# A change to a kernel

A Trainium2 kernel in raw Bass. Each change is traced through the code before it is run; then its result is given, and at the end why.

## The inputs

From the reference program:

~~~python
kernel_name = 'mk_conv_attn_hybrid_d4_conv_nchw512_r4_17d616'
~~~

The reference program's inputs, by name, type and shape:

~~~text
x: float32 [8, 128, 16, 16]
L0_conv_Wb: float32 [16, 128]
L0_conv_Wc: float32 [16, 128]
L0_conv_Wd: float32 [128, 128]
L0_conv_gamma: float32 [1]
L1_conv_W_qkv: float32 [384, 128]
L1_conv_b_qkv: float32 [384]
L1_conv_W_proj: float32 [128, 128]
L1_conv_b_proj: float32 [128]
L2_ffn_Wg: float32 [128, 8]
L2_ffn_W1: float32 [8, 128, 512]
L2_ffn_b1: float32 [8, 512]
L2_ffn_W2: float32 [8, 512, 128]
L2_ffn_b2: float32 [8, 128]
L3_attn_rope_cos: float32 [512, 16]
L3_attn_rope_sin: float32 [512, 16]
L3_attn_W_q: float32 [128, 128]
L3_attn_W_k: float32 [128, 128]
L3_attn_W_v: float32 [128, 128]
L3_attn_W_o: float32 [128, 128]
L3_attn_q_norm_w: float32 [16]
L3_attn_k_norm_w: float32 [16]
L3_ffn_router: float32 [128, 8]
L3_ffn_shared_gate: float32 [128, 64]
L3_ffn_shared_up: float32 [128, 64]
L3_ffn_shared_down: float32 [64, 128]
L3_ffn_W_gate: float32 [8, 128, 64]
L3_ffn_W_up: float32 [8, 128, 64]
L3_ffn_W_down: float32 [8, 64, 128]
~~~

## The kernel

This version passes the check below. Parts that the changes do not touch are left out, as marked.

~~~python
from contextlib import ExitStack
import concourse.bass as bass
from concourse import mybir
from concourse.alu_op_type import AluOpType as ALU
F32 = mybir.dt.float32
BF16 = mybir.dt.bfloat16
I32 = mybir.dt.int32
U32 = mybir.dt.uint32
ACT = mybir.ActivationFunctionType
AX = mybir.AxisListType
P = 128
IMAGES = 8
N = 256
TOKENS = IMAGES * N
GROUPS = 4
W = TOKENS // GROUPS
TILES = W // P
PAIR = W // N
NT = N // P
HEADS, HD = 8, 16
SLOTS = 4
# ... lines 22 to 28 left out
class Signal:
    def __init__(self, sem, per, ahead):
        self.sem, self.per, self.ahead = sem, per, per if ahead else 0
    def after(self, turn, count=None):
        return turn * self.per + self.ahead + (self.per if count is None else count)
    def before(self, turn):
        return turn * self.per + self.ahead
class Chain:
    def __init__(self, eng, sem, idle=None):
        self.eng, self.sem, self.idle, self.count, self.base = eng, sem, idle, 0, 0
    def turn(self, i, steps):
        self.base, self.count = i * steps, 0
    def __call__(self, ins):
# ... lines 42 to 44 left out
        if self.idle is not None:
            self.eng.sem_inc(self.idle, 1)
    def ended(self, steps):
        assert self.count == steps, f"a turn has {self.count} linked steps, not {steps}"
def kernel_body(nc, A, out):
    with ExitStack() as ctx:
        def sb(name, shape, dt=F32):
            return ctx.enter_context(nc.sbuf_tensor(name, shape, dt))
        def sem(name):
            return ctx.enter_context(nc.semaphore(name))
        def signal(name, per, ahead=False):
            return Signal(nc.alloc_semaphore(name=name), per, ahead)
        def over(signals):
            nc.clear_and_free_semaphores([s.sem for s in signals])
            nc.all_engine_barrier()
        bank = [ctx.enter_context(nc.psum_tensor(f"bank{k}", [P, 512], F32)) for k in range(8)]
        R = sb("R", [P, TOKENS])
        XN_C = sb("XN_C", [P, TOKENS])
        XN_T = sb("XN_T", [P, TOKENS])
        R_C = sb("R_C", [P, TOKENS])
        ident = sb("ident", [P, P])
        ones = sb("ones", [P, P])
        identb = sb("identb", [P, P], BF16)
        bandb = sb("bandb", [P, 2, KEYS], BF16)
        band = sb("band", [P, 2, KEYS])
        groups4 = sb("groups4", [P, P])
        wraw = sb("wraw", [P, 7, P])
        WbcT = sb("WbcT", [P, 48])
        WdT = sb("WdT", [P, P])
        Wqk1 = sb("Wqk1", [P, 2, P])
        WvT = sb("WvT", [P, P])
        Wp_raw = sb("Wp_raw", [P, 2, P])
        Wp1 = sb("Wp1", [P, 2, P])
        bqk = sb("bqk", [P, 2])
        bias_rows = sb("bias_rows", [P, P])
        bv_all = sb("bv_all", [P, P])
        bp_all = sb("bp_all", [P, P])
        gamma_all = sb("gamma_all", [P, 1])
        Wg = sb("Wg", [P, EXPERTS])
        W1 = sb("W1", [P, EXPERTS, FF])
        W2 = sb("W2", [P, FT, P])
        b1 = sb("b1", [P, FT])
        b2two = sb("b2two", [P, 1])
        Wqkv3 = sb("Wqkv3", [P, 3 * P])
        Wo3 = sb("Wo3", [P, 2, P])
# ... lines 90 to 99 left out
        Sdown = sb("Sdown", [EH, P])
        rows_f = sb("rows_f", [3 * EXPERTS, EXPERTS, EH])
        iota_i = sb("iota_i", [P, EXPERTS], I32)
        iota8 = sb("iota8", [P, EXPERTS])
        expert_rows = sb("expert_rows", [3 * EXPERTS, EXPERTS * EH], BF16)
        xs = sb("xs", [P, W])
        v_s = sb("v_s", [P, TILES, P])
        xT_s = sb("xT_s", [P, W])
        E_s = sb("E_s", [P, SLOTS, NT, N])
        ET_s = sb("ET_s", [P, SLOTS, 2, N])
        negmax = sb("negmax", [P, PAIR, HEADS, NT])
        rowsum = sb("rowsum", [P, PAIR, HEADS, NT])
        rinv = sb("rinv", [P, PAIR, HEADS, NT])
        o_raw = sb("o_raw", [P, 2, N])
        rx = sb("rx", [P, NT, 2, P])
        shift = sb("shift", [P, TILES])
        oT = sb("oT", [P, 2, N])
        q_s = o_raw[0:16, :, :].rearrange("p f n -> p (f n)")
        k_s = oT[0:16, :, :].rearrange("p f n -> p (f n)")
        r_s = sb("r_s", [P, W])
        xn_s = sb("xn_s", [P, W])
        stats = sb("stats", [P, TILES, 6])
        mv = sb("mv", [P, TILES, 2])
        mm_s = sb("mm_s", [P, PAIR, 2])
        gm = sb("gm", [P, PAIR, 2])
        var = sb("var", [P, 2 * TILES * 2 * HEADS])
        rstd = sb("rstd", [P, 2 * TILES * 2 * HEADS])
        ntmp = sb("ntmp", [P, 2 * TILES * 2 * HEADS])
        top2 = sb("top2", [P, TOKENS // P, 8])
        gate = sb("gate", [P, 5, TOKENS // P])
        y_s = sb("y_s", [P, W])
        idle = sem("idle")
        X = A["x"].rearrange("b c h w -> c b (h w)")
        OUT = out.rearrange("b c h w -> c b (h w)")
        def hold(eng):
            eng.sem_inc(idle, 1)
# ... lines 136 to 169 left out
                link(nc.vector.tensor_scalar(var[:, a:a + n], mv[:, a:a + n, 1], eps, None, ALU.add))
            elif k < NORM:
                newton_step(nc.vector, link, k - 3, rstd[:, a:a + n], var[:, a:a + n], ntmp[:, a:a + n])
            else:
                for t in tiles:
                    ins = nc.vector.tensor_scalar(xn_s[:, t * P:(t + 1) * P], r_s[:, t * P:(t + 1) * P],
                                                  mv[:, t, 0:1], rstd[:, t:t + 1], ALU.subtract, ALU.mult)
                ins.then_inc(done.sem, 1)
        NORM = 3 + RSQRT
        w_raw, w_c, w_l2, w_l3, w_pads = (sem(n) for n in (
            "w_raw_loaded", "w_conv_loaded", "w_layer2_loaded", "w_layer3_loaded", "pads_zero"))
        s_ident, s_wT, s_prep = sem("ident_ready"), sem("weights_turned"), sem("prep_steps")
        s_prep_p, s_zero, s_wp = sem("pool_prep_steps"), sem("raw_rows_zero"), sem("proj_columns_placed")
        x_in = [signal(f"l0_x_in{b}", 16) for b in range(PAIR)]
        with nc.Block() as block:
            @block.sync
            def _(sp):
                sp.wait_ge(s_zero, 2)
                sp.dma_start(wraw[0:16, 0, :], A["L0_conv_Wb"]).then_inc(w_raw, 16)
                sp.dma_start(wraw[32:48, 0, :], A["L0_conv_Wc"]).then_inc(w_raw, 16)
                sp.dma_start(wraw[:, 1, :], A["L0_conv_Wd"]).then_inc(w_raw, 16)
                sp.dma_start(wraw[:, 2:5, :], A["L1_conv_W_qkv"].rearrange("(k o) c -> o k c", k=3)).then_inc(w_raw, 16)
                sp.dma_start(wraw[:, 5, :], A["L1_conv_W_proj"]).then_inc(w_raw, 16)
                sp.dma_start(wraw[0:FT, 6, :], A["L2_ffn_b1"].rearrange("e (q f) -> (e q) f", f=P)).then_inc(w_raw, 16)
                sp.dma_start(wraw[32:32 + EXPERTS, 6, :], A["L2_ffn_b2"]).then_inc(w_raw, 16)
                for kind in range(2):
                    sp.dma_start(wraw[64 + kind:65 + kind, 6, :], A["L1_conv_b_qkv"][None, kind * P:(kind + 1) * P]).then_inc(w_raw, 16)
                sp.dma_start(gamma_all[:, :], A["L0_conv_gamma"][None, :].broadcast_to([P, 1])).then_inc(w_c, 16)
                sp.dma_start(bv_all[:, :], A["L1_conv_b_qkv"][None, 2 * P:3 * P].broadcast_to([P, P])).then_inc(w_c, 16)
                sp.dma_start(bp_all[:, :], A["L1_conv_b_proj"][None, :].broadcast_to([P, P])).then_inc(w_c, 16)
                for b in range(PAIR):
                    sp.dma_start(xs[:, b * N:(b + 1) * N], X[:, b, :]).then_inc(x_in[b].sem, 16)
            @block.gpsimd
            def _(pool):
                link = Chain(pool, s_prep_p)
                nc.gpsimd.memset(wraw[:, 0, :], 0.0).then_inc(s_zero, 1)
                nc.gpsimd.memset(wraw[:, 6, :], 0.0).then_inc(s_zero, 1)
                link(nc.gpsimd.memset(ones[:, :], 1.0))
                nc.gpsimd.affine_select(out=ident[:, :], in_=ones[:, :], compare_op=ALU.is_equal, fill=0.0,
                                        base=0, pattern=[[-1, P]], channel_multiplier=1).then_inc(s_ident, 1)
                link(nc.gpsimd.memset(groups4[:, :], 0.25))
                v = groups4[:, :].rearrange("p (g d) -> p g d", d=4)
                link(nc.gpsimd.affine_select(out=v, in_=v, compare_op=ALU.is_ge, fill=0.0, base=0,
                                             pattern=[[-4, P // 4], [0, 4]], channel_multiplier=1))
                link(nc.gpsimd.affine_select(out=v, in_=v, compare_op=ALU.is_ge, fill=0.0, base=3,
                                             pattern=[[4, P // 4], [0, 4]], channel_multiplier=-1))
                link(nc.gpsimd.memset(band[:, :, :], 0.0))
                link(nc.gpsimd.affine_select(out=band[:, :, :], in_=band[:, :, :], compare_op=ALU.is_ge, fill=NO_KEY,
                                             base=WIN, pattern=[[0, 2], [-1, KEYS]], channel_multiplier=1))
                link(nc.gpsimd.affine_select(out=band[:, :, :], in_=band[:, :, :], compare_op=ALU.is_gt, fill=NO_KEY,
                                             base=0, pattern=[[0, 2], [1, KEYS]], channel_multiplier=-1))
                link(nc.gpsimd.memset(band[:, 0, 0:WIN], NO_KEY))
                link(nc.gpsimd.tensor_copy(bandb[:, :, :], band[:, :, :]))
                link(nc.gpsimd.tensor_copy(identb[:, :], ident[:, :]))
                link(nc.gpsimd.memset(rows_f[:, :, :], 0.0))
                for part in range(3):
                    link(nc.gpsimd.affine_select(out=rows_f[:, :, :], in_=rows_f[:, :, :], compare_op=ALU.not_equal, fill=1.0,
                                                 base=-part * EXPERTS, pattern=[[-1, EXPERTS], [0, EH]], channel_multiplier=1))
                link(nc.gpsimd.tensor_copy(expert_rows[:, :], rows_f[:, :, :].rearrange("p e f -> p (e f)")))
                link(nc.gpsimd.iota(iota_i[:, :], pattern=[[1, EXPERTS]], base=0, channel_multiplier=0))
                link(nc.gpsimd.tensor_copy(iota8[:, :], iota_i[:, :]))
            @block.tensor
            def _(pe):
                pe.wait_ge(s_ident, 1)
                pe.wait_ge(w_raw, 9 * 16)
                pe.wait_ge(s_zero, 2)
                for n in range(5):
                    nc.tensor.transpose(bank[n][:, 0:P], wraw[:, n, :], ident[:, :]).then_inc(s_wT, 1)
                nc.tensor.transpose(bank[6][:, 0:P], wraw[:, 6, :], ident[:, :]).then_inc(s_wT, 1)
                pe.wait_ge(s_wp, 1)
                nc.tensor.transpose(bank[6][:, P:2 * P], bias_rows[:, :], ident[:, :]).then_inc(s_wT, 1)
                for half in range(2):
                    nc.tensor.transpose(bank[5][:, half * P:(half + 1) * P], Wp_raw[:, half, :], ident[:, :]).then_inc(s_wT, 1)
            @block.vector
            def _(dve):
                link = Chain(dve, s_prep)
                nc.vector.memset(Wo3[:, :, :], 0.0).then_inc(w_pads, 1)
                link(nc.vector.memset(Wp_raw[:, :, :], 0.0))
                dve.wait_ge(w_raw, 9 * 16)
                link(nc.vector.tensor_copy(bias_rows[:, :].rearrange("p (d h) -> p h d", h=HEADS),
                                           wraw[:, 6, :].rearrange("p (h d) -> p h d", d=HD)))
                nc.vector.tensor_copy(Wp_raw[:, :, :].rearrange("p f (j r) -> p (f j) r", r=32)[:, :, 0:HD],
                                      wraw[:, 5, :].rearrange("p (g d) -> p g d", d=HD)).then_inc(s_wp, 1)
                dve.wait_ge(s_wT, 9)
                nc.vector.tensor_copy(WbcT[:, :], bank[0][:, 0:48])
                nc.vector.tensor_copy(WdT[:, :], bank[1][:, 0:P])
                for kind in range(2):
                    nc.vector.tensor_copy(Wqk1[:, kind, :].rearrange("p (d h) -> p h d", h=HEADS),
                                          bank[2 + kind][:, 0:P].rearrange("p (h d) -> p h d", d=HD))
                nc.vector.tensor_copy(WvT[:, :], bank[4][:, 0:P])
                nc.vector.tensor_copy(Wp1[:, :, :].rearrange("p f c -> p (f c)"), bank[5][:, 0:2 * P])
                nc.vector.tensor_copy(b1[:, :], bank[6][:, 0:FT])
                nc.vector.tensor_scalar(bqk[:, 0:1], bank[6][:, P + 64:P + 65], HD ** -0.5, None, ALU.mult)
                nc.vector.tensor_copy(bqk[:, 1:2], bank[6][:, P + 65:P + 66])
                link(nc.vector.tensor_reduce(b2two[:, :], bank[6][:, FT:FT + EXPERTS], AX.X, ALU.add))
                link(nc.vector.tensor_scalar(b2two[:, :], b2two[:, :], 2.0, None, ALU.mult))
        def is_image(i, n):
            return not isinstance(i, int) or i * PAIR + n >= 0
        def image_turns(eng, steps):
            for i in range(2):
                for s in range(PAIR):
                    steps(i, s, True)
            with eng.Fori(2, GROUPS) as i:
                for s in range(PAIR):
                    steps(i, s, True)
            for s in range(3):
                steps(GROUPS, s, False)
        ps_q, ps_d = signal("l0_qk", PAIR), signal("l0_d", PAIR, True)
        a_q, a_d = signal("l0_qk_stored", PAIR), signal("l0_xT_and_d_stored", PAIR)
        s_S, s_nm, s_E = signal("l0_scores", PAIR), signal("l0_negmax", PAIR), signal("l0_exp", PAIR)
        s_ET, s_ETs, s_O = signal("l0_ET", PAIR), signal("l0_ET_stored", PAIR), signal("l0_O", PAIR)
        s_r, s_kept, s_rc, s_mm, s_gm, s_rs, s_done = (signal("l0_" + n, PAIR) for n in (
            "r", "r_kept", "r_c", "moments", "group_moments", "rstd", "done"))
        s_norm_w = sem("norm_w_scaled")
        s_link, s_ri, s_st = sem("l0_steps"), sem("l0_rinv"), sem("l0_stat_steps")
        with nc.Block() as block:
            @block.sync
            def _(sp):
                with sp.Fori(1, GROUPS) as i:
                    for b in range(PAIR):
                        sp.wait_ge(ps_d.sem, ps_d.after(i, b - 1))
                        sp.dma_start(xs[:, b * N:(b + 1) * N], X[:, bass.ds(i * PAIR + b, 1), :].rearrange("c o n -> c (o n)")).then_inc(x_in[b].sem, 16)
                sp.wait_ge(w_pads, 1)
                sp.dma_start(rope[:, 0, :, :], A["L3_attn_rope_cos"][0:N, :].rearrange("(t p) d -> p t d", p=P)).then_inc(w_l3, 16)
                sp.dma_start(rope[:, 1, :, :], A["L3_attn_rope_sin"][0:N, :].rearrange("(t p) d -> p t d", p=P)).then_inc(w_l3, 16)
                sp.dma_start(norm_w[:, 0, :], A["L3_attn_q_norm_w"][None, :].broadcast_to([P, HD])).then_inc(w_l3, 16)
                sp.dma_start(norm_w[:, 1, :], A["L3_attn_k_norm_w"][None, :].broadcast_to([P, HD])).then_inc(w_l3, 16)
                sp.dma_start(Wg[:, :], A["L2_ffn_Wg"]).then_inc(w_l2, 16)
                sp.dma_start(W1[:, :, :], A["L2_ffn_W1"].rearrange("e d f -> d e f")).then_inc(w_l2, 16)
                sp.dma_start(W2[:, :, :], A["L2_ffn_W2"].rearrange("e (q f) c -> f (e q) c", f=P)).then_inc(w_l2, 16)
                for n, name in enumerate(("L3_attn_W_q", "L3_attn_W_k", "L3_attn_W_v")):
                    sp.dma_start(Wqkv3[:, n * P:(n + 1) * P], A[name]).then_inc(w_l2, 16)
                for h in range(HEADS):
                    sp.dma_start(Wo3[32 * (h % SLOTS):32 * (h % SLOTS) + HD, h // SLOTS, :],
                                 A["L3_attn_W_o"][h * HD:(h + 1) * HD, :]).then_inc(w_l2, 16)
                sp.dma_start(router[:, :], A["L3_ffn_router"]).then_inc(w_l2, 16)
                sp.dma_start(Wgate[:, :, :], A["L3_ffn_W_gate"].rearrange("e d f -> d e f")).then_inc(w_l2, 16)
                sp.dma_start(Wup[:, :, :], A["L3_ffn_W_up"].rearrange("e d f -> d e f")).then_inc(w_l2, 16)
                sp.dma_start(Wdown[:, :, :], A["L3_ffn_W_down"].rearrange("(q e) f c -> (e f) q c", e=2)).then_inc(w_l2, 16)
                sp.dma_start(Sgate[:, :], A["L3_ffn_shared_gate"]).then_inc(w_l2, 16)
                sp.dma_start(Sup[:, :], A["L3_ffn_shared_up"]).then_inc(w_l2, 16)
                sp.dma_start(Sdown[:, :], A["L3_ffn_shared_down"]).then_inc(w_l2, 16)
            @block.tensor
            def _(pe):
                pe.sem_inc(ps_d.sem, ps_d.ahead)
                def steps(i, s, new):
                    n = s - 1
                    b = n % PAIR
                    if is_image(i, n) and (new or n < 0):
                        pe.wait_ge(s_E.sem, s_E.after(i, n + 1))
                        for t in range(NT):
                            for kt in range(NT):
                                ins = nc.tensor.transpose(bank[3][:, kt * N + t * P:kt * N + (t + 1) * P],
                                                          E_s[:, b, t, kt * P:(kt + 1) * P], ident[:, :])
                        ins.then_inc(s_ET.sem, 1)
                    if new:
                        pe.wait_ge(x_in[s].sem, x_in[s].after(i))
                        if is_image(i, s - 1):
                            pe.wait_ge(a_d.sem, a_d.after(i, s))
                        for t in range(NT):
                            a = s * N + t * P
                            nc.tensor.transpose(bank[0][:, t * P:(t + 1) * P], xs[:, a:a + P], ident[:, :])
                        nc.tensor.matmul(bank[1][0:48, 0:N], WbcT[:, :], xs[:, s * N:(s + 1) * N],
                                         start=True, stop=True).then_inc(ps_q.sem, 1)
                        for t in range(NT):
                            a = s * N + t * P
                            ins = nc.tensor.matmul(bank[0][:, N + t * P:N + (t + 1) * P], xs[:, a:a + P], WdT[:, :],
                                                   start=True, stop=True)
                        ins.then_inc(ps_d.sem, 1)
                    n = s - 3
                    if is_image(i, n) and (new or n < 0):
                        pe.wait_ge(s_mm.sem, s_mm.after(i, n + 1))
                        if is_image(i, n - 1):
                            pe.wait_ge(s_rs.sem, s_rs.after(i, n))
                        nc.tensor.matmul(bank[7][:, 0:2], groups4[:, :], mm_s[:, n % PAIR, :],
                                         start=True, stop=True).then_inc(s_gm.sem, 1)
                    n = s - 1
                    if is_image(i, n) and (new or n < 0):
                        pe.wait_ge(s_ETs.sem, s_ETs.after(i, n + 1))
                        pe.wait_ge(a_d.sem, a_d.after(i, n + 1))
                        if is_image(i, n - 1):
                            pe.wait_ge(s_r.sem, s_r.after(i, n))
                        for t in range(NT):
                            for kt in range(NT):
                                ins = nc.tensor.matmul(bank[4][:, t * P:(t + 1) * P], ET_s[:, b, kt, t * P:(t + 1) * P],
                                                       v_s[:, b * NT + kt, :], start=(kt == 0), stop=(kt == NT - 1))
                        ins.then_inc(s_O.sem, 1)
                    if new:
                        pe.wait_ge(a_q.sem, a_q.after(i, s + 1))
                        for t in range(NT):
                            ins = nc.tensor.matmul(bank[2][:, t * N:(t + 1) * N], q_s[:, s * N + t * P:s * N + (t + 1) * P],
                                                   k_s[:, s * N:(s + 1) * N], start=True, stop=True)
                        ins.then_inc(s_S.sem, 1)
                    if is_image(i, s - 2) and (new or s < 2):
                        n = s - 2
                        pe.wait_ge(s_r.sem, s_r.after(i, n + 1))
                        if is_image(i, n - 2):
                            pe.wait_ge(s_done.sem, s_done.after(i, n - 1))
                        for t in range(NT):
                            a = n % PAIR * N + t * P
                            ins = nc.tensor.transpose(bank[5 + n % PAIR][:, t * P:(t + 1) * P], r_s[:, a:a + P], ident[:, :])
                        ins.then_inc(s_rc.sem, 1)
                image_turns(pe, steps)
            @block.scalar
            def _(act):
                def steps(i, s, new):
                    at = slice(s % PAIR * N, (s % PAIR + 1) * N)
                    if new:
                        if is_image(i, s - 2):
                            act.wait_ge(s_r.sem, s_r.after(i, s - 1))
                        act.wait_ge(ps_q.sem, ps_q.after(i, s + 1))
                        nc.scalar.copy(q_s[:, at], bank[1][0:16, 0:N])
                        nc.scalar.copy(k_s[:, at], bank[1][32:48, 0:N]).then_inc(a_q.sem, 1)
                        act.wait_ge(ps_d.sem, ps_d.after(i, s + 1))
                        nc.scalar.copy(xT_s[:, at], bank[0][:, 0:N])
                        nc.scalar.copy(v_s[:, s * NT:(s + 1) * NT, :].rearrange("p t c -> p (t c)"), bank[0][:, N:2 * N]).then_inc(a_d.sem, 1)
                        act.wait_ge(s_nm.sem, s_nm.after(i, s + 1))
                        if is_image(i, s - 2):
                            act.wait_ge(s_ET.sem, s_ET.after(i, s - 1))
                        for t in range(NT):
                            ins = nc.scalar.activation(E_s[:, s, t, :], bank[2][:, t * N:(t + 1) * N], ACT.Exp,
                                                       bias=negmax[:, s, 0, t:t + 1], accum_out=rowsum[:, s, 0, t:t + 1])
                        ins.then_inc(s_E.sem, 1)
                    n = s - 3
                    b = n % PAIR
                    if is_image(i, n) and (new or n < 0):
                        act.wait_ge(s_rs.sem, s_rs.after(i, n + 1))
                        hold(act)
                        nc.scalar.activation(XN_C[:, bass.ds(i * W + n * N, N)], bank[5 + b][:, 0:N], ACT.Identity,
                                             bias=shift[:, b:b + 1], scale=rstd[:, b:b + 1]).then_inc(s_done.sem, 1)
                image_turns(act, steps)
            @block.vector
            def _(dve):
                link = Chain(dve, s_link)
                STEPS = RSQRT + 3
                def steps(i, s, new):
# ... lines 406 to 426 left out
                    if new:
                        dve.wait_ge(s_S.sem, s_S.after(i, s + 1))
                        nc.vector.tensor_reduce(negmax[:, s, 0, :], bank[2][:, :].rearrange("p (t k) -> p t k", t=NT),
                                                AX.X, ALU.max, negate=True).then_inc(s_nm.sem, 1)
# ... lines 431 to 475 left out
        over([ps_q, ps_d, a_q, a_d, s_S, s_nm, s_E, s_ET, s_ETs, s_O, s_r, s_kept, s_rc, s_mm, s_gm, s_rs, s_done])
# ... lines 477 to 500 left out
        xs_in = [signal(f"l1_xs_in{b}", 16) for b in range(2)]
        p_q, p_v, a_qk, v_st = signal("l1_qk", 2 * 2), signal("l1_v", 2, True), signal("l1_qk_stored", 2, True), signal("l1_v_stored", 2, True)
        s_c1, s_r1, s_c2, s_c3 = (signal("l1_part1", 2), signal("l1_rest1", 2), signal("l1_part2", 2),
                                  signal("l1_part3", 2, True))
        s_out = [signal(f"l1_parts_in_dram{b}", 6 * 16, True) for b in range(2)]
        s_vpad = sem("v_pads_set")
        qk_in = [signal(f"l1_stack_in{b}", STACK_DMAS * 16) for b in range(PAIR)]
        with nc.Block() as block:
            @block.sync
            def _(sp):
                for b in range(2):
                    sp.sem_inc(s_out[b].sem, s_out[b].ahead)
# ... lines 513 to 529 left out
            def _(pe):
                pe.sem_inc(p_v.sem, p_v.ahead)
# ... lines 532 to 544 left out
            def _(act):
                act.sem_inc(a_qk.sem, a_qk.ahead)
                with act.Fori(0, GROUPS // 2) as i:
                    for b in range(2):
# ... lines 549 to 556 left out
                        nc.scalar.copy(parts[:, b, 0, :, :], qk_f[:, b, :, :]).then_inc(s_c1.sem, 1)
                    for b in range(2):
                        act.wait_ge(s_r1.sem, s_r1.after(i, b + 1))
                        nc.scalar.copy(parts[:, b, 1, :, :], qk_f[:, b, :, :]).then_inc(s_c2.sem, 1)
            @block.vector
            def _(dve):
                dve.sem_inc(s_c3.sem, s_c3.ahead)
                dve.sem_inc(v_st.sem, v_st.ahead)
# ... lines 565 to 567 left out
                        nc.vector.tensor_tensor(vall[:, bass.ds((i * 2 + b) * W, W)].rearrange("p (t c) -> p t c", c=P),
                                                bank[3 * b + 2][:, :].rearrange("p (t c) -> p t c", c=P),
                                                bv_all[:, None, :].broadcast_to([P, TILES, P]), ALU.add).then_inc(v_st.sem, 1)
                        dve.wait_ge(s_c1.sem, s_c1.after(i, b + 1))
                        nc.vector.tensor_tensor(qk_f[:, b, :, :], qk_f[:, b, :, :], parts[:, b, 0, :, :], ALU.subtract).then_inc(s_r1.sem, 1)
                    for b in range(2):
                        dve.wait_ge(s_c2.sem, s_c2.after(i, b + 1))
                        nc.vector.tensor_tensor(parts[:, b, 2, :, :], qk_f[:, b, :, :], parts[:, b, 1, :, :], ALU.subtract).then_inc(s_c3.sem, 1)
            @block.gpsimd
            def _(pool):
                nc.gpsimd.memset(v_pad[:, :, :, :, :], 0.0).then_inc(s_vpad, 1)
                pool.wait_ge(s_vpad, 1)
        prep1.close()
        UNITS = PAIR * HEADS
        ET_LAG, PV_LAG = 2, 3
        ON_ACT = 8
        def exists(i, n):
            return n >= 0 or not (isinstance(i, int) and i == 0)
        INVERT, STORE, SPREAD, SCALE, PROJECT, ADD, NORMALISE, TURN = 2, 3, 4, 5, 6, 7, 4, 5
        def all_turns(eng, steps):
            for s in range(UNITS):
                steps(0, s, True)
            with eng.Fori(1, GROUPS) as i:
                for s in range(UNITS):
                    steps(i, s, True)
            for s in range(HEADS + TURN + 1):
                steps(GROUPS, s, False)
        def attention(name, windowed, Wp, qk_in):
            s_v = signal(name + "_v_padded", PAIR)
            s_S, s_nm, s_E = signal(name + "_scores", UNITS, True), signal(name + "_negmax", UNITS), signal(name + "_exp", UNITS)
            s_ET, s_PV = signal(name + "_ET", UNITS), signal(name + "_PV", UNITS, True)
            s_ETs, s_ETa = signal(name + "_ET_stored", UNITS - UNITS // ON_ACT), signal(name + "_ET_stored_act", UNITS // ON_ACT)
            s_o, s_rx, s_rT, s_oT, s_y = (signal(name + "_o", PAIR), signal(name + "_rinv_spread", PAIR), signal(name + "_rinvT", PAIR),
                                          signal(name + "_oT", PAIR), signal(name + "_y", PAIR))
            s_ri, s_mv, s_rs = signal(name + "_rinv", PAIR), signal(name + "_moments", PAIR), signal(name + "_rstd", PAIR)
            s_xn, s_xT, s_kept, s_done = (signal(name + "_xn", PAIR), signal(name + "_xnT", PAIR), signal(name + "_xn_kept", PAIR, True),
                                          signal(name + "_done", PAIR))
# ... lines 605 to 610 left out
            with nc.Block() as block:
                @block.sync
                def _(sp):
                    read_stack(sp, bass.ds(1, 1), 1, qk_in[1])
                    with sp.Fori(1, GROUPS) as i:
                        for b in range(PAIR):
                            sp.wait_ge(s_S.sem, s_S.after(i, (b - 1) * HEADS))
                            read_stack(sp, bass.ds(i * PAIR + b, 1), b, qk_in[b])
                @block.tensor
                def _(pe):
                    pe.sem_inc(s_S.sem, s_S.ahead)
                    pe.sem_inc(s_PV.sem, s_PV.ahead)
                    def scores(i, u):
# ... lines 624 to 626 left out
                        if exists(i, u - SLOTS):
                            pe.wait_ge(s_E.sem, s_E.after(i, u - SLOTS + 1))
                        q, k = stack[:, b, 0, h, :], stack[:, b, 1, h, :]
                        if windowed:
# ... lines 631 to 634 left out
                            nc.tensor.matmul(bank[j][:, KEYS:2 * KEYS], q[:, P:N], k[:, P - WIN:N],
                                             start=False, stop=True, skip_group_check=True).then_inc(s_S.sem, 1)
                        else:
# ... lines 638 to 640 left out
                            ins.then_inc(s_S.sem, 1)
                    def turn_exp(i, u):
                        pe.wait_ge(s_E.sem, s_E.after(i, u + 1))
                        if (u + ET_LAG) % HEADS == TURN + 1 and exists(i, (u + ET_LAG) // HEADS - 2):
# ... lines 645 to 658 left out
                    def values(i, u):
# ... lines 660 to 666 left out
                        rows, at = slice(32 * (h % SLOTS), 32 * (h % SLOTS) + 32), h // SLOTS * N
                        if windowed:
                            for t in range(NT):
                                nc.tensor.matmul(bank[6][rows, at + t * P:at + (t + 1) * P], v_pad[:, b, t, h, :],
                                                 ET_s[:, u % SLOTS, 0, t * P:(t + 1) * P], start=True, stop=(t == 0),
                                                 skip_group_check=True)
                            nc.tensor.matmul(bank[6][rows, at + P:at + N], v_pad[P - WIN:P, b, 0, h, :],
                                             ET_s[P - WIN:P, u % SLOTS, 1, 0:P], start=False, stop=True,
                                             skip_group_check=True).then_inc(s_PV.sem, 1)
                        else:
                            for kt in range(NT):
                                ins = nc.tensor.matmul(bank[6][rows, at:at + N], v_pad[:, b, kt, h, :],
                                                       ET_s[:, u % SLOTS, kt, :], start=(kt == 0), stop=(kt == NT - 1))
                            ins.then_inc(s_PV.sem, 1)
                    def steps(i, s, new):
# ... lines 682 to 688 left out
                        if r == TURN and exists(i, image - 1):
# ... lines 690 to 700 left out
                        if r == SPREAD and exists(i, image) and (new or image < 0):
# ... lines 702 to 709 left out
                        if r == PROJECT and exists(i, image) and (new or image < 0):
                            pe.wait_ge(s_oT.sem, s_oT.after(i, image + 1))
                            for t in range(NT):
                                for half in range(2):
                                    ins = nc.tensor.matmul(bank[7][:, t * P:(t + 1) * P], oT[:, half, t * P:(t + 1) * P],
# ... lines 715 to 718 left out
                def _(act):
                    def steps(i, s, new):
                        r, image = s % HEADS, s // HEADS - 1
                        if r == NORMALISE and exists(i, image - 1):
# ... lines 723 to 728 left out
                        if r == TURN and exists(i, image - 1):
                            act.wait_ge(s_xT.sem, s_xT.after(i, image))
                            hold(act)
                            nc.scalar.copy(XN_C[:, bass.ds(i * W + (image - 1) * N, N)],
                                           bank[4 + (s - ET_LAG + 1) % 2][:, 0:N]).then_inc(s_done.sem, 1)
                        if r == STORE and exists(i, image) and (new or image < 0):
# ... lines 735 to 737 left out
                            nc.scalar.copy(o_raw[:, :, :].rearrange("p f n -> p (f n)"), bank[6][:, :]).then_inc(s_o.sem, 1)
# ... lines 739 to 742 left out
                            for t in range(NT):
                                ins = nc.scalar.copy(rx[:, t, :, :].rearrange("p f (j r) -> p (f j) r", r=32),
                                                     of[:, t, :, None].broadcast_to([P, HEADS, 32]))
                            ins.then_inc(s_rx.sem, 1)
                        if new:
                            act.wait_ge(s_nm.sem, s_nm.after(i, s + 1))
# ... lines 749 to 759 left out
                            ins.then_inc(s_E.sem, 1)
                        u = s - ET_LAG
                        if exists(i, u) and (new or u < 0) and u % ON_ACT == ON_ACT - 1:
# ... lines 763 to 765 left out
                            nc.scalar.copy(ET_s[:, u % SLOTS, :, :].rearrange("p k n -> p (k n)")[:, 0:turned],
# ... lines 767 to 769 left out
                def _(dve):
                    link = Chain(dve, s_link)
                    STEPS = 3
                    def steps(i, s, new):
                        r, image = s % HEADS, s // HEADS - 1
                        if new:
                            dve.wait_ge(s_S.sem, s_S.after(i, s + 1))
                            nc.vector.tensor_reduce(negmax[:, s // HEADS, s % HEADS, :],
                                                    bank[s % SLOTS][:, 0:width].rearrange("p (t k) -> p t k", t=NT),
                                                    AX.X, ALU.max, negate=True).then_inc(s_nm.sem, 1)
# ... lines 780 to 786 left out
                        if r == INVERT and exists(i, image) and (new or image < 0):
                            if exists(i, image - 1):
                                dve.wait_ge(s_rx.sem, s_rx.after(i, image))
                            dve.wait_ge(s_E.sem, s_E.after(i, (image + 1) * HEADS))
                            nc.vector.reciprocal(rinv[:, image % PAIR, :, :], rowsum[:, image % PAIR, :, :]).then_inc(s_ri.sem, 1)
                        if r == SCALE and exists(i, image) and (new or image < 0):
                            dve.wait_ge(s_rT.sem, s_rT.after(i, image + 1))
                            dve.wait_ge(s_o.sem, s_o.after(i, image + 1))
                            nc.vector.tensor_tensor(oT[:, :, :].rearrange("p f n -> p (f n)"), o_raw[:, :, :].rearrange("p f n -> p (f n)"),
                                                    bank[7][:, :], ALU.mult).then_inc(s_oT.sem, 1)
                        if r == ADD and exists(i, image) and (new or image < 0):
# ... lines 798 to 810 left out
                            dve.sem_inc(s_mv.sem, 1)
# ... lines 812 to 814 left out
                def _(pool):
# ... lines 816 to 838 left out
                    pool.sem_inc(s_kept.sem, s_kept.ahead)
# ... lines 840 to 863 left out
        xs_in = [signal(f"l2_xs_in{b}", 16) for b in range(PAIR)]
        s_S, s_nm, s_E = signal("l2_scores", PAIR, True), signal("l2_negmax", PAIR), signal("l2_exp", PAIR)
        s_ET, s_ETs, s_O = signal("l2_ET", PAIR), signal("l2_ET_stored", PAIR), signal("l2_O", PAIR)
        s_r, s_rs, s_xn, s_xT, s_kept, s_done = (signal("l2_" + n, PAIR) for n in ("r", "rstd", "xn", "xnT", "r_kept", "done"))
        s_link = sem("l2_steps")
        with nc.Block() as block:
            @block.sync
            def _(sp):
                with sp.Fori(0, GROUPS) as i:
                    for b in range(PAIR):
                        sp.wait_ge(s_S.sem, s_S.after(i, b - 1))
                        sp.dma_start(xs[:, b * N:(b + 1) * N], XN_C[:, bass.ds(i * W + b * N, N)]).then_inc(xs_in[b].sem, 16)
            @block.tensor
            def _(pe):
                def steps(i, s, new):
                    n = s - 1
                    b = n % PAIR
                    if is_image(i, n) and (new or n < 0):
                        pe.wait_ge(s_E.sem, s_E.after(i, n + 1))
# ... lines 883 to 889 left out
                    if new:
                        pe.wait_ge(xs_in[s].sem, xs_in[s].after(i))
                        if is_image(i, s - 2):
                            pe.wait_ge(s_E.sem, s_E.after(i, s - 1))
                        for t in range(NT):
                            a = s * N + t * P
                            ins = nc.tensor.matmul(bank[s][:, t * N:(t + 1) * N], xs[:, a:a + P], xs[:, s * N:(s + 1) * N],
                                                   start=True, stop=True)
                        ins.then_inc(s_S.sem, 1)
# ... lines 899 to 918 left out
                pe.sem_inc(s_S.sem, s_S.ahead)
                image_turns(pe, steps)
            @block.scalar
            def _(act):
                def steps(i, s, new):
                    if new:
                        act.wait_ge(s_nm.sem, s_nm.after(i, s + 1))
# ... lines 926 to 930 left out
                        ins.then_inc(s_E.sem, 1)
                    n = s - 3
                    if is_image(i, n) and (new or n < 0):
                        act.wait_ge(s_xT.sem, s_xT.after(i, n + 1))
                        hold(act)
                        nc.scalar.copy(XN_C[:, bass.ds(i * W + n * N, N)], bank[6 + n % PAIR][:, 0:N]).then_inc(s_done.sem, 1)
# ... lines 937 to 947 left out
            def _(dve):
                link = Chain(dve, s_link)
                def steps(i, s, new):
# ... lines 951 to 976 left out
                    if new:
                        dve.wait_ge(s_S.sem, s_S.after(i, s + 1))
                        nc.vector.tensor_reduce(negmax[:, s, 0, :], bank[s][:, :].rearrange("p (t k) -> p t k", t=NT),
                                                AX.X, ALU.max, negate=True).then_inc(s_nm.sem, 1)
# ... lines 981 to 1002 left out
        with nc.Block() as block:
# ... lines 1004 to 1021 left out
            def _(act):
                act.wait_ge(s_gap, 1)
                nc.scalar.activation(gate[:, 1, :], gate[:, 0, :], ACT.Exp).then_inc(s_e, 1)
                for k in range(2 * GROUPS):
                    act.wait_ge(s_pb, k + 1)
                    nc.scalar.copy(PB[:, k * W:(k + 1) * W], bank[k % 4][:, :]).then_inc(s_pbs, 1)
# ... lines 1028 to 1039 left out
        s_U, s_z, s_g, s_h, s_D = (signal(n, FT) for n in ("ff_up", "ff_gated", "ff_gelu", "ff_hidden", "ff_down"))
        s_ys, s_yT, s_xn, s_xT = (signal("ff_y_stored", 1), signal("ff_yT", 1), signal("ff_xn", 1), signal("ff_xnT", 1))
# ... lines 1042 to 1053 left out
        with nc.Block() as block:
# ... lines 1055 to 1104 left out
            def _(act):
                def steps(i, s, new):
# ... lines 1107 to 1115 left out
                    if s == XN_KEEP and exists(i, -1):
                        act.wait_ge(s_xT.sem, s_xT.after(i, 0))
                        hold(act)
                        nc.scalar.copy(XN_C[:, bass.ds(i * W - W, W)], bank[5][:, :])
# ... lines 1120 to 1141 left out
        xs_in = [signal(f"l3_xs_in{b}", 16) for b in range(2)]
        s_out = [signal(f"l3_parts_in_dram{b}", 6 * 16, True) for b in range(2)]
        qk_in3 = [signal(f"l3_stack_in{b}", STACK_DMAS * 16) for b in range(PAIR)]
        s_proj, s_qks, s_st = signal("l3_qkv", 2 * TILES, True), signal("l3_qk_stored", 2), signal("l3_qkv_stored", 2 * TILES, True)
        s_sq, s_rms, s_rot, s_qp, s_qT = (signal("l3_squares", 2), signal("l3_rms", 2), signal("l3_rotated", 2),
                                          signal("l3_qk_ready", 2, True), signal("l3_qkT", 2, True))
        s_c1, s_r1, s_c2, s_c3 = (signal("l3_part1", 2), signal("l3_rest1", 2, True), signal("l3_part2", 2),
                                  signal("l3_part3", 2, True))
        s_link = sem("l3_prep_steps")
        with nc.Block() as block:
            @block.sync
            def _(sp):
                for b in range(2):
                    sp.sem_inc(s_out[b].sem, s_out[b].ahead)
# ... lines 1156 to 1172 left out
            def _(pe):
                pe.sem_inc(s_proj.sem, s_proj.ahead)
                pe.sem_inc(s_qT.sem, s_qT.ahead)
# ... lines 1176 to 1190 left out
            def _(act):
                act.sem_inc(s_st.sem, s_st.ahead)
                with act.Fori(0, GROUPS // 2) as i:
                    for b in range(2):
                        act.wait_ge(s_qp.sem, s_qp.after(i, b - 1))
                        for t in range(TILES):
                            act.wait_ge(s_proj.sem, s_proj.after(i, b * TILES + t + 1))
                            hold(act)
                            ins = nc.scalar.copy(qk3[:, b, t, :], bank[t][:, 0:2 * P])
                            if t == TILES - 1:
                                ins.then_inc(s_qks.sem, 1)
                            nc.scalar.copy(vall[:, bass.ds((i * 2 + b) * W + t * P, P)], bank[t][:, 2 * P:3 * P]).then_inc(s_st.sem, 1)
                        act.wait_ge(s_qks.sem, s_qks.after(i, b + 1))
                        nc.scalar.activation(qa[:, b, :, :], qk3[:, b, :, :], ACT.Square).then_inc(s_sq.sem, 1)
                    for b in range(2):
                        act.wait_ge(s_out[b].sem, s_out[b].before(i))
                        act.wait_ge(s_qT.sem, s_qT.after(i, b + 1))
                        for kind in range(2):
                            ins = nc.scalar.copy(parts3[:, b, 0, kind, :], bank[4 + 2 * b + kind][:, :])
                        ins.then_inc(s_c1.sem, 1)
                    for b in range(2):
                        act.wait_ge(s_r1.sem, s_r1.after(i, b + 1))
                        nc.scalar.copy(parts3[:, b, 1, :, :], rest3[:, b, :, :]).then_inc(s_c2.sem, 1)
            @block.vector
            def _(dve):
# ... lines 1216 to 1218 left out
                for ahead in (s_qp, s_r1, s_c3):
                    dve.sem_inc(ahead.sem, ahead.ahead)
# ... lines 1221 to 1275 left out
        s_lg, s_sh, s_pe, s_wp, s_wT, s_rT, s_rc = (sem("l3_" + n) for n in (
            "logits", "shifted", "router_exp", "weight_parts", "weightsT", "residualT", "residual_c"))
        s_link = sem("router_steps")
        with nc.Block() as block:
            @block.tensor
            def _(pe):
# ... lines 1282 to 1290 left out
                for t in range(ALL):
                    nc.tensor.matmul(bank[t // TILES][0:PARTS * EXPERTS, t % TILES * P:(t % TILES + 1) * P],
                                     w_parts[:, t, :, :], identb[:, :], start=True, stop=True).then_inc(s_wT, 1)
            @block.scalar
            def _(act):
                act.wait_ge(s_sh, 1)
                nc.scalar.activation(pr[:, 1, :, :], pr[:, 0, :, :], ACT.Exp).then_inc(s_pe, 1)
                for g in range(GROUPS):
                    act.wait_ge(s_rT, (g + 1) * TILES)
                    nc.scalar.copy(R_C[:, g * W:(g + 1) * W], bank[g][:, :]).then_inc(s_rc, 1)
                for g in range(GROUPS):
                    act.wait_ge(s_wT, (g + 1) * TILES)
                    nc.scalar.copy(wT[:, g * W:(g + 1) * W], bank[g][0:PARTS * EXPERTS, :])
# ... lines 1304 to 1334 left out
        s_G, s_Up, s_si, s_m, s_c, s_Dn = (signal(n, BLOCKS) for n in ("ex_gate", "ex_up", "ex_silu", "ex_product", "ex_weighted", "ex_down"))
        s_rw = signal("ex_weights", BLOCKS - 1)
        s_out, s_sum = signal("out_stored", 16, True), signal("ex_sum", 1, True)
        with nc.Block() as block:
# ... lines 1339 to 1374 left out
            def _(dve):
                dve.sem_inc(s_sum.sem, s_sum.ahead)
                with dve.Fori(0, GROUPS) as i:
                    for n in range(BLOCKS):
# ... lines 1379 to 1390 left out
                        else:
                            dve.sem_inc(s_c.sem, 1)
# ... lines 1393 to 1396 left out
            def _(sp):
                sp.sem_inc(s_out.sem, s_out.ahead)
# ... lines 1399 to 1402 left out
_INS = ["x", "L0_conv_Wb", "L0_conv_Wc", "L0_conv_Wd", "L0_conv_gamma", "L1_conv_W_qkv", "L1_conv_b_qkv",
# ... lines 1404 to 1422 left out
~~~

## The check

Each version is built for the chip and then run in the instruction-level simulator with its race detector on. The run must end, and the outputs must be finite and agree with the reference within bounds. A version can fail by a data race, a semaphore race, a deadlock, NaN or inf, wrong values, a read of memory that it has not written, or a refusal by the build. The simulator fills memory that was never written with NaN and refuses most reads of bytes that still belong to an earlier tile. The race detector takes semaphore waits and drains, with what follows from them, as order. Queue order serves between TensorE's matmuls and transposes, except in the row-tile case below; on another engine it does not order a compute instruction's write after an earlier compute instruction's read, whatever the distance. It also counts as data races, when nothing orders them, two engines on one PSUM bank and 32-partition quadrant, reads included; two matmuls from different row tiles of one tiling mode into one bank and quadrant; and two Pool instructions in which different Q7 cores both read or both write the same 16 partitions, the cores being counted from each operand's start partition. A wait on an engine's compute instruction covers its earlier compute instructions. Most reads of SBUF or PSUM bytes last written under another tensor's name are refused, padding included.

## Change 1, to the kernel above

~~~diff
--- before.py
+++ after.py
@@ -583,7 +583,7 @@
         ON_ACT = 8
         def exists(i, n):
             return n >= 0 or not (isinstance(i, int) and i == 0)
-        INVERT, STORE, SPREAD, SCALE, PROJECT, ADD, NORMALISE, TURN = 2, 3, 4, 5, 6, 7, 4, 5
+        INVERT, STORE, SPREAD, SCALE, PROJECT, ADD, NORMALISE, TURN = 1, 3, 5, 6, 7, 7, 6, 7
         def all_turns(eng, steps):
             for s in range(UNITS):
                 steps(0, s, True)
~~~

### Trace

1. The diff has one hunk, one tuple. INVERT goes 2→1, STORE stays 3, SPREAD 4→5, SCALE 5→6, PROJECT 6→7, ADD stays 7, NORMALISE 4→6, TURN 5→7. It moves the DVE reciprocal (`rinv`), the PE transposes into `bank[7]`, the DVE product `oT`, the PE projection, the ACT normalise, and the PE/ACT turn through `bank[4 + ...]`. It also alters `range(HEADS + TURN + 1)` from 14 to 16 and the test `(u + ET_LAG) % HEADS == TURN + 1`.

2. INVERT at r=1. For the image of units 0..7 this is s=9. The wait is `s_E.after(i, (image + 1) * HEADS)`, satisfied by the exp of unit 7, which ACT issues in step 7. Does DVE hold up that exp? The negmax of unit 7 belongs to DVE step 7, before step 9. No cycle arises, and the reciprocal follows every `rowsum` write through this wait.

3. STORE, SPREAD, SCALE. With PV_LAG = 3, unit 7 is multiplied at s=10 (r=2), and STORE at r=3 is unchanged. SCALE at r=6 waits `s_rT.after(i, image + 1)` and `s_o.after(i, image + 1)`, from r=5 and r=3. The order of production is kept. The PE guard before SPREAD is in left-out lines.

4. PROJECT and ADD now share r=7. PE waits `s_oT.after(i, image + 1)`, incremented by DVE in step 6. The guard of ADD is left out, but its natural producer, the projection in PE step 7, needs only DVE step 6. Could this close a cycle with TURN in the same PE step? TURN needs the normalised tile, which ACT produces at r=6. ACT at r=7 waits `s_xT.after(i, image)`, which PE gives in step 7 without needing ACT's step-7 exp on the printed lines. No cycle is seen.

5. Epilogue: `range(16)` runs s=0..15. TURN fires at s=7 (image-1 = -2) and s=15 (image-1 = -1), so both last images are still turned. The old range of 14 ended at s=13, with r=5. The count agrees with the new constant.

6. The banks of TURN. ACT reads `bank[4 + (s - ET_LAG + 1) % 2][:, 0:N]`. At s=7 that is 4 + 6%2 = bank 4; at s=15 it is 4 + 14%2 = bank 4. The expression names the bank of unit s-1, the next one that `turn_exp` will use, at step s+1. So the next turn into bank 4 is unit 6, in PE step 8, or unit 14 in the step after s=15. Something must hold it until ACT has copied bank 4 into `XN_C`.

7. What holds it? `turn_exp` prints `if (u + ET_LAG) % HEADS == TURN + 1 and exists(i, (u + ET_LAG) // HEADS - 2):`. Before the change TURN + 1 = 6, so u=4 (s=6) and u=12 (s=14) matched, exactly the step after TURN at s=5 and 13, and the image index equals `image - 1`. After the change TURN + 1 = 8. A value modulo 8 lies in 0..7 and never equals 8. The branch is dead for every u. Its body is left out, but its position and index identify it as the guard for the copy of the turned image.

8. Does another wait cover the same copy? PE step 8 waits `s_E.after(i, u + 1)` with u=6, the exp of unit 6, in ACT step 6. The ACT copy sits in ACT step 7, ahead of the exp of unit 7, so E(6) says nothing about it. `scores` waits for E of u-4; covering the copy would need E(7), that is scores of unit 11 before this turn. The exact lead is left out, but `s_S` is consumed at count s+1 and four score banks are in use, so scores of unit 8 or 9 near step 8 wait only for E(4) or E(5). `values` for unit 5 concerns ET stores of unit 5, made by DVE. The ACT-made ET store is only for u%8 == 7, at s=9. PROJECT's `s_oT` in PE step 7 leads to DVE step 6 and ACT STORE at r=3. None reaches ACT step 7.

9. First occurrence: inside `eng.Fori(1, GROUPS)`, i=1, s=7, where `exists(i, -2)` is true. PE transposes xn into bank 4 and raises `s_xT`. ACT begins its bank 4 read, and PE step 8 transposes unit 6 into bank 4. It is TensorE write against ScalarE read on the same bank and all quadrants. The Trainium skill's PSUM page says two engines on one bank and quadrant at once collide and are not arbitrated, so a semaphore guard is required.

10. Weighing: the stage reordering itself looks consistent, and no deadlock follows from the printed waits. The lost guard holds on every schedule as missing order; stale or overwritten `XN_C` values would be a consequence behind it. The forecast is a data race on bank 4 between the ACT copy of the turned image and the next exp turn on PE.

Verdict before the run: it fails with a data race (chance of passing: 5 in 100).

### Result

The version failed with a data race.

~~~text
PsumBankConflict: PSUM bank conflict (core 0): Activation READ(bank4) and the earlier PE WRITE(bank4) both use PSUM bank 4, partitions 0-31, and nothing orders them: the earlier instruction is PE instruction #381 and engine Activation is only synchronized with PE instructions through #369.
Prior Instruction I-1672 :  PE Matmult out=[dt.float32@bank4_set+384:[[512, 128], [1, 128]]] in=[dt.float32@ident_set:[[128, 128], [1, 128]], dt.float32@E_s_set+1408:[[2048, 128], [1, 128]]] start_tensor_calc=True stop_tensor_calc=True is_transpose=True tile_size=(128, 128) tile_position=(0, 0)  update:S[l1_ET]++1
Current Instruction I-1992 : ACT TensorCopy out=[dt.float32@XN_C_set:R[Activation_tmp_1999][[2048, 128], [1, 256]]] in=[dt.float32@bank4_set:[[512, 128], [1, 256]]]  update:S[l1_done]++1
~~~

## Trying a fix

Steps 6 to 9 found this fault. PE #381 is the I-1672 transpose from `E_s` into `bank4` (`l1_ET`); I-1992 is ACT's `l1_done` copy, synchronized only through PE #369. The repair must restore the order with `s_done`, across the modulo wrap and with the image index one lower.

~~~diff
--- before.py
+++ after.py
@@ -642,4 +642,6 @@
                     def turn_exp(i, u):
                         pe.wait_ge(s_E.sem, s_E.after(i, u + 1))
+                        if (u + ET_LAG) % HEADS == (TURN + 1) % HEADS and exists(i, (u + ET_LAG - TURN - 1) // HEADS - 2):
+                            pe.wait_ge(s_done.sem, s_done.after(i, (u + ET_LAG - TURN - 1) // HEADS - 1))
                         if (u + ET_LAG) % HEADS == TURN + 1 and exists(i, (u + ET_LAG) // HEADS - 2):
                             pe.wait_ge(s_done.sem, s_done.after(i, (u + ET_LAG) // HEADS - 1))
~~~

At s=8 the wait asks for `s_done.after(i, -1)`, and at s=0 for `s_done.after(i, -2)`, exactly the images turned in the preceding step. ACT makes that copy without needing PE's later step, so no cycle is visible. The old branch stays dead, since its hidden count likely belongs to the unwrapped step. Hidden waits around the moved stages remain the main risk, but most producers keep their order. Chance of passing: 72 in 100.

The patched version passed the check.

The run confirms that the added wait orders ACT's copy before the next turn into bank 4, and that the moved stages finish without deadlock; the patched version was not run on a chip. It cures the fault and keeps the whole tuple. It gives up only the unguarded overlap. The count of the old branch is not hidden, as the try has it: the diff prints it. At s=8 it would be `s_done.after(i, 0)`, one copy more than has been made by then, so wrapping the old test alone would not do. The branch stays dead because a value modulo 8 never equals `TURN + 1`, which is 8. At i = 1, s = 0 the count is 0, so that wait holds nothing. `TURN = 6` could revive the old guard, at the price of part of the change.

## Why change 1 failed

The rule is the check's: two engines on one PSUM bank and 32-partition quadrant need an order, reads included. Before the change the branch in `turn_exp` was live, inside the `Fori`, in the step after each turn, and held the wait for the copy, as the context lines of the patch print it. After the change no value of `u` reaches that wait.

A chip could be harmed too: the Trainium skill's PSUM page says such accesses, when they overlap in time, raise `PSUM_COLLISION` and can return wrong reads, and PE may overwrite the turned image before it is copied.

The trace in hindsight. Step 7 decided it, with the modulus that can never equal 8; steps 6 and 8 supplied the bank and the missing cover. Step 9 sketched the read starting first; the message lists the PE write as the earlier one, which the same missing order permits. The race settles the guard doubt of steps 7 and 8. Steps 3 and 4 rest on left-out guards, step 7 on a body of the branch that was left out of the listing and that the patch's context lines now confirm, and step 8 on an unseen lead of the scores. The first run stopped at the race; the patched version ran to the end with the moved stages, which bears out the absence of a deadlock expected in steps 2, 4 and 10.

To carry over. When a schedule phase in a modulo pipeline is moved, evaluate every comparison derived from it, such as `TURN + 1` against a value modulo `HEADS`; at the last phase the sum leaves the range and the guard it selects silently disappears. A guard that wraps into the next period also needs its image index lowered by one.
